# Two transformer layers with linear and biased attention and routed experts

A Trainium2 kernel in Tile, and a series of changes to it. Each change is traced through the code, then its result is given.

The kernel keeps four batches of 1024 tokens in the resident SBUF tile `x` and runs two layers over it. Layer 0 loops over batches with linear attention and an MLP, then a routed expert block; its weight matrices sit in `w0` and its larger working tiles in `p0` and `p0f`. After `l0.close()`, layer 1 runs softmax attention with a distance bias from `p1`, then eight experts and a shared path from `p2`. TensorE writes into a PSUM pool of four one-bank slots and two two-bank slots, Vector and Scalar evacuate them, GpSimd does part of the elementwise work, and Sync and Scalar issue the DMAs. Dependencies tracked per tile and slot release order every engine; no semaphore is written by hand.

## The inputs

The reference program's inputs, by name, type and shape:

~~~text
L0_attn_x: float32 [4, 1024, 128]
L0_attn_norm1_g: float32 [128]
L0_attn_norm1_b: float32 [128]
L0_attn_qkv_w: float32 [384, 128]
L0_attn_proj_w: float32 [128, 128]
L0_attn_proj_b: float32 [128]
L0_attn_norm2_g: float32 [128]
L0_attn_norm2_b: float32 [128]
L0_attn_fc1_w: float32 [512, 128]
L0_attn_fc1_b: float32 [512]
L0_attn_fc2_w: float32 [128, 512]
L0_attn_fc2_b: float32 [128]
L0_ffn_shared_up: float32 [2, 64, 128]
L0_ffn_shared_down: float32 [2, 128, 64]
L0_ffn_routed_up: float32 [16, 64, 128]
L0_ffn_routed_down: float32 [16, 128, 64]
L0_ffn_router_w: float32 [16, 128]
L0_c: float32 [4, 128]
L0_wmod: float32 [128, 768]
L1_attn_ln_gamma: float32 [128]
L1_attn_ln_beta: float32 [128]
L1_attn_Wq: float32 [128, 1024]
L1_attn_Wk: float32 [128, 1024]
L1_attn_Wv: float32 [128, 1024]
L1_attn_Wo: float32 [1024, 128]
L1_ffn_gate_W: float32 [8, 128]
L1_ffn_w1_e: float32 [8, 128, 512]
L1_ffn_w3_e: float32 [8, 128, 512]
L1_ffn_w2_e: float32 [8, 512, 128]
L1_ffn_w1_s: float32 [8, 128, 64]
L1_ffn_w3_s: float32 [8, 128, 64]
L1_ffn_w2_s: float32 [8, 64, 128]
L1_c: float32 [4, 128]
L1_wmod: float32 [128, 768]
~~~

## The kernel

This version passes the check below.

~~~python
from contextlib import ExitStack
import concourse.bass as bass
import concourse.tile as tile
from concourse import mybir
from concourse.masks import make_identity
from concourse._compat import with_exitstack
F32 = mybir.dt.float32
AF = mybir.ActivationFunctionType
ALU = mybir.AluOpType
AX = mybir.AxisListType
PSUM = bass.MemoryType.PSUM
P = 128
B = 4
S = 1024
NT = S // P
D = 128
HEADS0 = 16
DH0 = D // HEADS0
HID0 = 512
R0, K0, E0 = 16, 4, 64
HEADS1, DH1 = 16, 64
PAIRS = HEADS1 // 2
E1, K1, FF1 = 8, 2, 512
NFC = FF1 // P
EPS = 1e-5
EPS_ATTN = 1e-6
BIG = 3.0e38
SPAN = 2 * S - P
@with_exitstack
def two_layers(ctx: ExitStack, tc: tile.TileContext, a: dict, out: bass.AP):
    nc = tc.nc
    const = ctx.enter_context(tc.tile_pool(name="const", bufs=1))
    small = ctx.enter_context(tc.tile_pool(name="small", bufs=2))
    psum = ctx.enter_context(tc.tile_pool(name="psum", bufs=4, space=PSUM))
    def bank(shape):
        return psum.tile(shape, F32, tag="one", name="bank")
    def two_banks():
        return psum.tile([P, S], F32, tag="two", name="two_banks", bufs=2)
    def load(pool, name, shape, src, eng=nc.sync):
        t = pool.tile(shape, F32, name=f"w_{name}")
        eng.dma_start(out=t, in_=src)
        return t
    l0 = ExitStack()
    w0 = l0.enter_context(tc.tile_pool(name="w0", bufs=1))
    cT = [load(w0, f"cT{i}", [D, B], a[f"L{i}_cT"], nc.scalar) for i in range(2)]
    wmod = [None, None]
    wmod[0] = load(w0, "wmod0", [D, 6 * D], a["L0_wmod"], nc.scalar)
    x = const.tile([P, B * NT, D], F32, name="x")
    for b in range(B):
        nc.sync.dma_start(
            out=x[:, b * NT : (b + 1) * NT, :],
            in_=a["L0_attn_x"][b].rearrange("(n p) d -> p n d", p=P),
        )
    def column(name, src):
        return load(const, name, [P, 1], src, nc.scalar)
    def row(name, src):
        return load(w0, name, [P, D], src.to_broadcast([P, D]), nc.scalar)
    g1c = column("g1c", a["L0_attn_norm1_g"])
    b1c = column("b1c", a["L0_attn_norm1_b"])
    wqkvT = load(w0, "wqkvT", [D, 3 * D], a["L0_attn_qkv_wT"], nc.scalar)
    projT = load(w0, "projT", [D, D], a["L0_attn_proj_wT"], nc.scalar)
    projb = row("projb", a["L0_attn_proj_b"])
    g2c = column("g2c", a["L0_attn_norm2_g"])
    b2c = column("b2c", a["L0_attn_norm2_b"])
    fc1T = load(w0, "fc1T", [D, HID0], a["L0_attn_fc1_wT"], nc.scalar)
    fc1b = load(w0, "fc1b", [P, HID0 // P], a["L0_attn_fc1_b"], nc.scalar)
    fc2T = load(w0, "fc2T", [P, HID0 // P, D], a["L0_attn_fc2_wT"].rearrange("(c p) d -> p c d", p=P), nc.scalar)
    fc2b = row("fc2b", a["L0_attn_fc2_b"])
    wmod[1] = load(w0, "wmod1", [D, 6 * D], a["L1_wmod"], nc.scalar)
    routerT = load(w0, "routerT", [D, R0], a["L0_ffn_router_wT"])
    supT = load(w0, "supT", [D, P], a["L0_ffn_shared_upT"])
    sdown = load(w0, "sdown", [P, D], a["L0_ffn_shared_downT"])
    rupT = load(w0, "rupT", [D, R0 * E0], a["L0_ffn_routed_upT"])
    rdown = load(w0, "rdown", [P, R0 * E0 // P, D], a["L0_ffn_routed_downT"].rearrange("(c p) d -> p c d", p=P))
    gamma1 = column("gamma1", a["L1_attn_ln_gamma"])
    beta1 = column("beta1", a["L1_attn_ln_beta"])
    wq = load(const, "wq", [D, HEADS1 * DH1], a["L1_attn_Wq"])
    wk = load(const, "wk", [D, HEADS1 * DH1], a["L1_attn_Wk"])
    wv = load(const, "wv", [D, HEADS1 * DH1], a["L1_attn_Wv"])
    wo = load(const, "wo", [P, PAIRS, D], a["L1_attn_Wo"].rearrange("(c p) d -> p c d", p=P))
    gateT = load(const, "gateT", [D, E1], a["L1_ffn_gate_WT"])
    w1s = load(const, "w1s", [D, 8, FF1 // 8], a["L1_ffn_w1_s"].rearrange("n d f -> d n f"))
    w3s = load(const, "w3s", [D, 8, FF1 // 8], a["L1_ffn_w3_s"].rearrange("n d f -> d n f"))
    w2s = load(const, "w2s", [P, NFC, D], a["L1_ffn_w2_s"].rearrange("(c m) f d -> (m f) c d", m=2))
    w1e = const.tile([D, E1, FF1], F32, name="w1e")
    w3e = const.tile([D, E1, FF1], F32, name="w3e")
    w2e = const.tile([P, E1, NFC, D], F32, name="w2e")
    for e in range(0, E1, 2):
        two = slice(e, e + 2)
        nc.sync.dma_start(out=w1e[:, two, :], in_=a["L1_ffn_w1_e"][two].rearrange("e d f -> d e f"))
        nc.sync.dma_start(out=w3e[:, two, :], in_=a["L1_ffn_w3_e"][two].rearrange("e d f -> d e f"))
        nc.sync.dma_start(
            out=w2e[:, two, :, :].rearrange("p e c d -> p (e c) d"),
            in_=a["L1_ffn_w2_e"][two].rearrange("e (c p) d -> p (e c) d", p=P),
        )
    ident = const.tile([P, P], F32, name="ident")
    make_identity(nc, ident)
    mhalf = const.tile([P, NT], F32, name="mhalf")
    nc.gpsimd.memset(mhalf, -0.5)
    heads = w0.tile([P, D + HEADS0], F32, name="heads")
    nc.gpsimd.memset(heads, 1.0)
    for lo, width in ((0, DH0), (D, 1)):
        blk = heads[:, lo : lo + HEADS0 * width]
        nc.gpsimd.affine_select(
            out=blk, in_=blk, compare_op=ALU.is_ge, fill=0.0, base=0,
            pattern=[[-DH0, HEADS0], [0, width]], channel_multiplier=1,
        )
        nc.gpsimd.affine_select(
            out=blk, in_=blk, compare_op=ALU.is_ge, fill=0.0, base=DH0 - 1,
            pattern=[[DH0, HEADS0], [0, width]], channel_multiplier=-1,
        )
    spread = w0.tile([R0, R0 * E0], F32, name="spread")
    nc.gpsimd.memset(spread, 1.0)
    nc.gpsimd.affine_select(
        out=spread, in_=spread, compare_op=ALU.is_ge, fill=0.0, base=0,
        pattern=[[1, R0 * E0]], channel_multiplier=-E0,
    )
    nc.gpsimd.affine_select(
        out=spread, in_=spread, compare_op=ALU.is_ge, fill=0.0, base=E0 - 1,
        pattern=[[-1, R0 * E0]], channel_multiplier=E0,
    )
    def modulation(i, pool):
        rows = pool.tile([P, B, 4, D], F32, name=f"rows{i}")
        cols = pool.tile([P, 2, B], F32, name=f"cols{i}")
        sc = small.tile([D, B], F32, name="sc")
        nc.scalar.activation(sc, cT[i], AF.Silu)
        for b in range(B):
            scb = small.tile([D, P], F32, name="scb", bufs=2)
            nc.vector.tensor_copy(scb, sc[:, b : b + 1].to_broadcast([D, P]))
            ps = bank([P, 4, D])
            nc.tensor.matmul(ps[:, 0:3, :], lhsT=scb, rhs=wmod[i][:, 0 : 3 * D], start=True, stop=True)
            nc.tensor.matmul(ps[:, 3, :], lhsT=scb, rhs=wmod[i][:, 5 * D : 6 * D], start=True, stop=True)
            nc.vector.tensor_copy(rows[:, b, 0, :], ps[:, 0, :])
            nc.vector.tensor_scalar(rows[:, b, 1, :], ps[:, 1, :], 1.0, None, ALU.add)
            sign = small.tile([P, 2, D], F32, name="sign", bufs=2)
            nc.vector.tensor_scalar(sign, ps[:, 2:4, :], 0.0, 2.0, ALU.is_ge, ALU.mult)
            size = small.tile([P, 2, D], F32, name="size", bufs=2)
            nc.scalar.activation(size, ps[:, 2:4, :], AF.Abs)
            nc.vector.tensor_scalar(size, size, 0.25, None, ALU.max)
            nc.vector.scalar_tensor_tensor(rows[:, b, 2:4, :], sign, -1.0, size, ALU.add, ALU.mult)
        ps = bank([P, 2, B])
        for j in range(2):
            nc.tensor.matmul(ps[:, j, :], lhsT=wmod[i][:, (3 + j) * D : (4 + j) * D], rhs=sc, start=True, stop=True)
        nc.vector.tensor_copy(cols[:, 0, :], ps[:, 0, :])
        nc.vector.tensor_scalar(cols[:, 1, :], ps[:, 1, :], 1.0, None, ALU.add)
        return rows, cols
    def over_tiles(r, n=NT):
        return r.unsqueeze(1).to_broadcast([P, n, D])
    def normalize(dst, src):
        st = small.tile([P, NT, 6], F32, name="st")
        mv = small.tile([P, NT, 2], F32, name="mv")
        for t in range(NT):
            nc.vector.bn_stats(st[:, t, :], src[:, t, :])
            nc.vector.bn_aggr(mv[:, t, :], st[:, t, :])
        rstd = small.tile([P, NT], F32, name="rstd")
        nc.vector.tensor_scalar(rstd, mv[:, :, 1], EPS, None, ALU.add)
        nc.gpsimd.tensor_tensor(rstd, rstd, mhalf, ALU.pow)
        for t in range(NT):
            nc.vector.tensor_scalar(
                dst[:, t, :], src[:, t, :], mv[:, t, 0:1], rstd[:, t : t + 1], ALU.subtract, ALU.mult
            )
    def to_features(dst, src, scale, bias):
        for g in range(NT // 4):
            ps = bank([P, 4, P])
            for t in range(4):
                nc.tensor.transpose(ps[:, t, :], src[:, 4 * g + t, :], ident)
            to = dst[:, g * 512 : (g + 1) * 512].rearrange("p (n t) -> p n t", n=4)
            if g % 2:
                nc.vector.tensor_scalar(to, ps, scale, bias, ALU.mult, ALU.add)
            else:
                nc.scalar.activation(to, ps, AF.Identity, bias=bias, scale=scale)
    def chosen(hT, wT, n, k):
        ps = bank([P, NT, n])
        for t in range(NT):
            nc.tensor.matmul(ps[:, t, :], lhsT=hT[:, t * P : (t + 1) * P], rhs=wT, start=True, stop=True)
        m = small.tile([P, NT], F32, name="m")
        nc.vector.tensor_reduce(m, ps, AX.X, ALU.max)
        e = small.tile([P, NT, n], F32, name="e")
        nc.vector.tensor_tensor(e, ps, m.unsqueeze(2).to_broadcast([P, NT, n]), ALU.subtract)
        nc.scalar.activation(e, e, AF.Exp)
        s = small.tile([P, NT], F32, name="s")
        nc.vector.tensor_reduce(s, e, AX.X, ALU.add)
        nc.vector.reciprocal(s, s)
        w = n + 8 - k
        probs = small.tile([P, NT, w], F32, name="probs")
        nc.gpsimd.memset(probs[:, :, n:w], -1.0)
        nc.vector.tensor_tensor(probs[:, :, 0:n], e, s.unsqueeze(2).to_broadcast([P, NT, n]), ALU.mult)
        top = small.tile([P, NT, 8], F32, name="top")
        for t in range(NT):
            nc.vector.max(top[:, t, :], probs[:, t, 0:n])
        nc.vector.memset(top[:, :, k:8], -1.0)
        rest = small.tile([P, NT, w], F32, name="rest")
        for t in range(NT):
            nc.vector.match_replace(rest[:, t, :], top[:, t, :], probs[:, t, :], 0.0)
        gates = small.tile([P, NT, n], F32, name="gates")
        nc.vector.tensor_tensor(gates, probs[:, :, 0:n], rest[:, :, 0:n], ALU.subtract)
        return gates
    def tiles_of(b):
        return x[:, b * NT : (b + 1) * NT, :]
    rows0, cols0 = modulation(0, w0)
    def act(pool, name, bufs=2):
        return pool.tile([P, NT, D], F32, tag=name, name=name, bufs=bufs)
    def elu1(p0, dst, ps):
        neg = p0.tile(list(ps.shape), F32, tag="neg", name="neg", bufs=3)
        nc.vector.tensor_scalar(neg, ps, 0.0, None, ALU.min)
        nc.scalar.activation(neg, neg, AF.Exp)
        nc.vector.scalar_tensor_tensor(dst, ps, 0.0, neg, ALU.max, ALU.add)
    l0a = ExitStack()
    p0 = l0a.enter_context(tc.tile_pool(name="p0", bufs=2))
    for b in range(B):
        xb = tiles_of(b)
        xn = act(p0, "xn")
        normalize(xn, xb)
        h0 = act(p0, "h0", 1)
        nc.vector.tensor_tensor(h0, xn, over_tiles(rows0[:, b, 1, :]), ALU.mult)
        nc.gpsimd.tensor_tensor(h0, h0, over_tiles(rows0[:, b, 0, :]), ALU.add)
        hn = act(p0, "xn")
        normalize(hn, h0)
        hT = p0.tile([D, S], F32, tag="hT", name="hT")
        to_features(hT, hn, g1c, b1c)
        nc.gpsimd.tensor_tensor(h0, h0, over_tiles(projb), ALU.add)
        qT = p0.tile([D, S], F32, tag="qT", name="qT", bufs=1)
        for g in range(2):
            ps = bank([D, 512])
            nc.tensor.matmul(ps, lhsT=wqkvT[:, 0:D], rhs=hT[:, g * 512 : (g + 1) * 512], start=True, stop=True)
            elu1(p0, qT[:, g * 512 : (g + 1) * 512], ps)
        kv = p0.tile([P, NT, 2 * D + 1], F32, tag="kv", name="kv", bufs=1)
        nc.gpsimd.memset(kv[:, :, 2 * D : 2 * D + 1], 1.0)
        for g in range(NT // 2):
            ps = bank([P, 2, 2 * D])
            for t in range(2):
                tok = slice((2 * g + t) * P, (2 * g + t + 1) * P)
                nc.tensor.matmul(ps[:, t, :], lhsT=hT[:, tok], rhs=wqkvT[:, D : 3 * D], start=True, stop=True)
            elu1(p0, kv[:, 2 * g : 2 * g + 2, 0:D], ps[:, :, 0:D])
            nc.scalar.copy(kv[:, 2 * g : 2 * g + 2, D : 2 * D], ps[:, :, D : 2 * D])
        ps = bank([D, D + 1])
        for t in range(NT):
            nc.tensor.matmul(ps, lhsT=kv[:, t, 0:D], rhs=kv[:, t, D : 2 * D + 1], start=(t == 0), stop=(t == NT - 1))
        kvd = p0.tile([D, D + HEADS0], F32, tag="kvd", name="kvd")
        ksum = small.tile([D, 1], F32, name="ksum")
        nc.scalar.copy(ksum, ps[:, D : D + 1])
        nc.vector.tensor_tensor(kvd[:, 0:D], ps[:, 0:D], heads[:, 0:D], ALU.mult)
        nc.vector.tensor_scalar(kvd[:, D:], heads[:, D:], ksum, None, ALU.mult)
        den = bank([P, NT, HEADS0])
        for t in range(NT):
            nc.tensor.matmul(den[:, t, :], lhsT=qT[:, t * P : (t + 1) * P], rhs=kvd[:, D:], start=True, stop=True)
        z = small.tile([P, NT, HEADS0], F32, name="z")
        nc.vector.tensor_scalar(z, den, EPS_ATTN, None, ALU.add)
        nc.vector.reciprocal(z, z)
        at = act(p0, "xn")
        for g in range(2):
            num = bank([P, 4, D])
            for t in range(4):
                tok = slice((4 * g + t) * P, (4 * g + t + 1) * P)
                nc.tensor.matmul(num[:, t, :], lhsT=qT[:, tok], rhs=kvd[:, 0:D], start=True, stop=True)
            nc.vector.tensor_tensor(
                at[:, 4 * g : 4 * g + 4, :].rearrange("p t (h d) -> p (t h) d", d=DH0),
                num.rearrange("p t (h d) -> p (t h) d", d=DH0),
                z[:, 4 * g : 4 * g + 4, :].rearrange("p t h -> p (t h)").unsqueeze(2).to_broadcast([P, 4 * HEADS0, DH0]),
                ALU.mult,
            )
        atT = p0.tile([D, S], F32, tag="hT", name="atT")
        for g in range(2):
            ps = bank([P, 4, P])
            for t in range(4):
                nc.tensor.transpose(ps[:, t, :], at[:, 4 * g + t, :], ident)
            to = atT[:, g * 512 : (g + 1) * 512].rearrange("p (n t) -> p n t", n=4)
            nc.scalar.copy(to, ps)
        x1 = act(p0, "x1", 1)
        for g in range(2):
            ps = bank([P, 4, D])
            for t in range(4):
                tok = slice((4 * g + t) * P, (4 * g + t + 1) * P)
                nc.tensor.matmul(ps[:, t, :], lhsT=atT[:, tok], rhs=projT, start=True, stop=True)
            nc.vector.tensor_tensor(x1[:, 4 * g : 4 * g + 4, :], ps, h0[:, 4 * g : 4 * g + 4, :], ALU.add)
        xn = act(p0, "xn")
        normalize(xn, x1)
        hT = p0.tile([D, S], F32, tag="hT", name="h2T")
        to_features(hT, xn, g2c, b2c)
        nc.gpsimd.tensor_tensor(x1, x1, over_tiles(fc2b), ALU.add)
        for g in range(2):
            gT = p0.tile([P, HID0 // P, 512], F32, tag="hid", name="gT")
            for f in range(HID0 // P):
                ps = bank([P, 512])
                nc.tensor.matmul(
                    ps, lhsT=fc1T[:, f * P : (f + 1) * P], rhs=hT[:, g * 512 : (g + 1) * 512], start=True, stop=True
                )
                nc.scalar.activation(gT[:, f, :], ps, AF.Gelu, bias=fc1b[:, f : f + 1])
            ps = bank([P, 4, D])
            for t in range(4):
                for f in range(HID0 // P):
                    nc.tensor.matmul(
                        ps[:, t, :], lhsT=gT[:, f, t * P : (t + 1) * P], rhs=fc2T[:, f, :],
                        start=(f == 0), stop=(f == HID0 // P - 1),
                    )
            four = slice(4 * g, 4 * g + 4)
            y = p0.tile([P, 4, D], F32, tag="y", name="y")
            nc.vector.tensor_tensor(y, ps, x1[:, four, :], ALU.add)
            nc.gpsimd.tensor_tensor(y, y, over_tiles(rows0[:, b, 2, :], 4), ALU.mult)
            nc.gpsimd.tensor_tensor(xb[:, four, :], xb[:, four, :], y, ALU.add)
    l0a.close()
    p0 = l0.enter_context(tc.tile_pool(name="p0f", bufs=2))
    NR = R0 * E0 // P
    for b in range(B):
        xb = tiles_of(b)
        xn = act(p0, "xn")
        normalize(xn, xb)
        hT = p0.tile([D, S], F32, tag="hT", name="hT")
        to_features(hT, xn, cols0[:, 1, b : b + 1], cols0[:, 0, b : b + 1])
        gates = chosen(hT, routerT, R0, K0)
        gatesT = p0.tile([R0, S], F32, tag="gatesT", name="gatesT", bufs=1)
        for g in range(2):
            ps = bank([R0, 4, P])
            for t in range(4):
                nc.tensor.transpose(ps[:, t, :], gates[:, 4 * g + t, :], ident)
            nc.vector.tensor_copy(gatesT[:, g * 512 : (g + 1) * 512].rearrange("p (n t) -> p n t", n=4), ps)
        for g in range(2):
            tok = slice(g * 512, (g + 1) * 512)
            hid = p0.tile([P, NR + 1, 512], F32, tag="hid", name="hid")
            for c in range(NR + 1):
                ps = bank([P, 512])
                up = rupT[:, c * P : (c + 1) * P] if c < NR else supT
                nc.tensor.matmul(ps, lhsT=up, rhs=hT[:, tok], start=True, stop=True)
                nc.scalar.activation(hid[:, c, :], ps, AF.Gelu)
                if c < NR:
                    gs = bank([P, 512])
                    nc.tensor.matmul(gs, lhsT=spread[:, c * P : (c + 1) * P], rhs=gatesT[:, tok], start=True, stop=True)
                    nc.vector.tensor_tensor(hid[:, c, :], hid[:, c, :], gs, ALU.mult)
            ps = bank([P, 4, D])
            for t in range(4):
                for c in range(NR + 1):
                    down = rdown[:, c, :] if c < NR else sdown
                    nc.tensor.matmul(
                        ps[:, t, :], lhsT=hid[:, c, t * P : (t + 1) * P], rhs=down, start=(c == 0), stop=(c == NR)
                    )
            four = slice(4 * g, 4 * g + 4)
            y = p0.tile([P, 4, D], F32, tag="y", name="y")
            nc.vector.tensor_tensor(y, ps, over_tiles(rows0[:, b, 3, :], 4), ALU.mult)
            nc.gpsimd.tensor_tensor(xb[:, four, :], xb[:, four, :], y, ALU.add)
    rows1, cols1 = modulation(1, const)
    l0.close()
    with tc.tile_pool(name="p1", bufs=2) as p1:
        dist = p1.tile([P, SPAN], F32, tag="dist", name="dist", bufs=1)
        nc.gpsimd.iota(dist, pattern=[[-1, SPAN]], base=S - P, channel_multiplier=1, allow_small_or_imprecise_dtypes=True)
        nc.vector.scalar_tensor_tensor(dist, dist, -1.0, dist, ALU.mult, ALU.min)
        for b in range(B):
            xb = tiles_of(b)
            h = p1.tile([P, NT, D], F32, tag="h", name="h", bufs=1)
            normalize(h, xb)
            nc.gpsimd.tensor_tensor(h, h, over_tiles(rows1[:, b, 1, :]), ALU.mult)
            nc.gpsimd.tensor_tensor(h, h, over_tiles(rows1[:, b, 0, :]), ALU.add)
            normalize(h, h)
            xnT = p1.tile([D, S], F32, tag="xnT", name="xnT", bufs=1)
            to_features(xnT, h, gamma1, beta1)
            wog = p1.tile([P, PAIRS, D], F32, tag="wog", name="wog", bufs=1)
            nc.gpsimd.tensor_tensor(wog, wo, rows1[:, b, 2, :].unsqueeze(1).to_broadcast([P, PAIRS, D]), ALU.mult)
            for grp in range(PAIRS // 4):
                oT = p1.tile([P, 4, S], F32, tag="oT", name="oT", bufs=1)
                for pp in range(4):
                    pair = 4 * grp + pp
                    cols = slice(pair * P, (pair + 1) * P)
                    qT = p1.tile([P, S], F32, tag="qT", name="qT")
                    kT = p1.tile([P, S], F32, tag="kT", name="kT")
                    for g in range(2):
                        tok = slice(g * 512, (g + 1) * 512)
                        ps = bank([P, 512])
                        nc.tensor.matmul(ps, lhsT=wq[:, cols], rhs=xnT[:, tok], start=True, stop=True)
                        nc.scalar.mul(qT[:, tok], ps, DH1 ** -0.5)
                        ps = bank([P, 512])
                        nc.tensor.matmul(ps, lhsT=wk[:, cols], rhs=xnT[:, tok], start=True, stop=True)
                        nc.vector.tensor_copy(kT[:, tok], ps)
                    v = p1.tile([P, NT, P], F32, tag="v", name="v")
                    for g in range(2):
                        ps = bank([P, 4, P])
                        for t in range(4):
                            tok = slice((4 * g + t) * P, (4 * g + t + 1) * P)
                            nc.tensor.matmul(ps[:, t, :], lhsT=xnT[:, tok], rhs=wv[:, cols], start=True, stop=True)
                        nc.scalar.copy(v[:, 4 * g : 4 * g + 4, :], ps)
                    o = p1.tile([P, NT, P], F32, tag="o", name="o", bufs=1)
                    for j in range(2):
                        hd = slice(j * DH1, (j + 1) * DH1)
                        slope = 2.0 ** (-8.0 / (HEADS1 - (2 * pair + j)))
                        bias = p1.tile([P, SPAN], F32, tag="bias", name="bias")
                        nc.gpsimd.tensor_scalar(bias, dist, slope, 1.0, ALU.mult, ALU.mult)
                        sums = small.tile([P, NT], F32, name="sums")
                        po = bank([P, NT, DH1])
                        for i in range(NT):
                            ps = two_banks()
                            for g in range(2):
                                half = slice(g * 512, (g + 1) * 512)
                                nc.tensor.matmul(
                                    ps[:, half], lhsT=qT[hd, i * P : (i + 1) * P], rhs=kT[hd, half], start=True, stop=True
                                )
                            p = p1.tile([P, S], F32, tag="p", name="p", bufs=3)
                            least = small.tile([P, 1], F32, name="least")
                            c0 = S - P - i * P
                            nc.vector.tensor_tensor_reduce(
                                p, ps, bias[:, c0 : c0 + S], scale=-1.0, scalar=BIG, op0=ALU.add, op1=ALU.min,
                                accum_out=least,
                            )
                            nc.scalar.activation(p, p, AF.Exp, bias=least, scale=-1.0, accum_out=sums[:, i : i + 1])
                            pT = p1.tile([P, NT, P], F32, tag="pT", name="pT")
                            for g in range(2):
                                pt = bank([P, 4, P])
                                for t in range(4):
                                    key = slice((4 * g + t) * P, (4 * g + t + 1) * P)
                                    nc.tensor.transpose(pt[:, t, :], p[:, key], ident)
                                if g:
                                    nc.scalar.copy(pT[:, 4:8, :], pt)
                                else:
                                    nc.vector.tensor_copy(pT[:, 0:4, :], pt)
                            for t in range(NT):
                                nc.tensor.matmul(
                                    po[:, i, :], lhsT=pT[:, t, :], rhs=v[:, t, hd], start=(t == 0), stop=(t == NT - 1)
                                )
                        nc.vector.reciprocal(sums, sums)
                        nc.vector.tensor_tensor(
                            o[:, :, hd], po, sums.unsqueeze(2).to_broadcast([P, NT, DH1]), ALU.mult
                        )
                    for g in range(2):
                        ps = bank([P, 4, P])
                        for t in range(4):
                            nc.tensor.transpose(ps[:, t, :], o[:, 4 * g + t, :], ident)
                        to = oT[:, pp, g * 512 : (g + 1) * 512].rearrange("p (n t) -> p n t", n=4)
                        nc.vector.tensor_copy(to, ps)
                for g in range(2):
                    ps = bank([P, 4, D])
                    for t in range(4):
                        tok = slice((4 * g + t) * P, (4 * g + t + 1) * P)
                        for pp in range(4):
                            nc.tensor.matmul(
                                ps[:, t, :], lhsT=oT[:, pp, tok], rhs=wog[:, 4 * grp + pp, :],
                                start=(pp == 0), stop=(pp == 3),
                            )
                    four = slice(4 * g, 4 * g + 4)
                    nc.vector.tensor_tensor(xb[:, four, :], ps, xb[:, four, :], ALU.add)
    with tc.tile_pool(name="p2", bufs=2) as p2:
        for b in range(B):
            xb = tiles_of(b)
            xn = p2.tile([P, NT, D], F32, tag="xn", name="xn")
            normalize(xn, xb)
            hT = p2.tile([D, S], F32, tag="hT", name="hT")
            to_features(hT, xn, cols1[:, 1, b : b + 1], cols1[:, 0, b : b + 1])
            gates = chosen(hT, gateT, E1, K1)
            nc.vector.tensor_scalar(gates, gates, 0.5, None, ALU.mult)
            for g in range(2):
                tok = slice(g * 512, (g + 1) * 512)
                acc = p2.tile([P, 4, D], F32, tag="acc", name="acc")
                for e in range(-1, E1):
                    w1 = w1s.rearrange("d n f -> d (n f)") if e < 0 else w1e[:, e, :]
                    w3 = w3s.rearrange("d n f -> d (n f)") if e < 0 else w3e[:, e, :]
                    w2 = w2s if e < 0 else w2e[:, e, :, :]
                    hid = p2.tile([P, NFC, 512], F32, tag="hid", name="hid")
                    for f in range(NFC):
                        fc = slice(f * P, (f + 1) * P)
                        p_g = bank([P, 512])
                        nc.tensor.matmul(p_g, lhsT=w1[:, fc], rhs=hT[:, tok], start=True, stop=True)
                        p_u = psum.tile([P, 512], F32, tag="two", name="p_u", bufs=2)
                        nc.tensor.matmul(p_u, lhsT=w3[:, fc], rhs=hT[:, tok], start=True, stop=True)
                        nc.scalar.activation(hid[:, f, :], p_g, AF.Silu)
                        nc.vector.tensor_tensor(hid[:, f, :], hid[:, f, :], p_u, ALU.mult)
                    ps = bank([P, 4, D])
                    for t in range(4):
                        for f in range(NFC):
                            nc.tensor.matmul(
                                ps[:, t, :], lhsT=hid[:, f, t * P : (t + 1) * P], rhs=w2[:, f, :],
                                start=(f == 0), stop=(f == NFC - 1),
                            )
                    if e < 0:
                        nc.vector.tensor_scalar(acc, ps, 0.5 / 8, None, ALU.mult)
                        continue
                    for t in range(4):
                        nc.vector.scalar_tensor_tensor(
                            acc[:, t, :], ps[:, t, :], gates[:, 4 * g + t, e : e + 1], acc[:, t, :], ALU.mult, ALU.add
                        )
                four = slice(4 * g, 4 * g + 4)
                nc.gpsimd.tensor_tensor(acc, acc, over_tiles(rows1[:, b, 3, :], 4), ALU.mult)
                nc.gpsimd.tensor_tensor(acc, acc, xb[:, four, :], ALU.add)
                nc.sync.dma_start(
                    out=out[b].rearrange("(n p) d -> p n d", p=P)[:, four, :], in_=acc
                )
_AS_GIVEN = [
    "L0_attn_x", "L0_wmod", "L1_wmod", "L1_attn_Wq", "L1_attn_Wk", "L1_attn_Wv", "L1_attn_Wo",
    "L1_ffn_w1_e", "L1_ffn_w3_e", "L1_ffn_w2_e", "L1_ffn_w1_s", "L1_ffn_w3_s", "L1_ffn_w2_s",
]
_TRANSPOSED = ["L0_c", "L1_c", "L0_attn_qkv_w", "L0_attn_proj_w", "L0_attn_fc1_w", "L0_attn_fc2_w", "L0_ffn_router_w", "L1_ffn_gate_W"]
_COLUMNS = ["L0_attn_norm1_g", "L0_attn_norm1_b", "L0_attn_norm2_g", "L0_attn_norm2_b", "L1_attn_ln_gamma", "L1_attn_ln_beta"]
_ROWS = ["L0_attn_proj_b", "L0_attn_fc2_b"]
def kernel(**inputs):
    import numpy as _np
    import concourse.bacc as _bacc
    import concourse.tile as _tile
    from concourse import mybir as _mybir
    from concourse.bass_utils import run_bass_kernel_spmd as _run
    i = {k: _np.asarray(v) for k, v in inputs.items()}
    laid = {n: i[n] for n in _AS_GIVEN}
    laid |= {n + "T": i[n].T for n in _TRANSPOSED}
    laid |= {n: i[n].reshape(D, 1) for n in _COLUMNS}
    laid |= {n: i[n].reshape(1, D) for n in _ROWS}
    laid["L0_attn_fc1_b"] = i["L0_attn_fc1_b"].reshape(HID0 // P, P).T
    for n in ("shared", "routed"):
        laid[f"L0_ffn_{n}_upT"] = i[f"L0_ffn_{n}_up"].reshape(-1, D).T
        laid[f"L0_ffn_{n}_downT"] = i[f"L0_ffn_{n}_down"].transpose(0, 2, 1).reshape(-1, D)
    nc = _bacc.Bacc("TRN2", target_bir_lowering=False, num_devices=1)
    arrays, args = {}, {}
    for name, v in laid.items():
        v = _np.ascontiguousarray(v)
        arrays[f"in_{name}_dram"] = v
        args[name] = nc.dram_tensor(f"in_{name}_dram", v.shape, _mybir.dt.from_np(v.dtype), kind="ExternalInput").ap()
    out = nc.dram_tensor("out_0_dram", (B, S, D), F32, kind="ExternalOutput").ap()
    with _tile.TileContext(nc) as tc:
        two_layers(tc, args, out)
    r = _run(nc, [arrays], core_ids=[0])
    return r.results[0]["out_0_dram"]
~~~

## The check

Each version is built for the chip and then run in the instruction-level simulator with its race detector on. The run must end, and the outputs must be finite and agree with the reference within bounds. A version can fail by a data race (a PSUM bank conflict among them), a semaphore race, a deadlock, NaN or inf, wrong values, a read of memory that it has not written, or a refusal by the build. The simulator fills memory that was never written with NaN and refuses most reads of bytes that still belong to an earlier tile. Tile gives a tile its slot at its first write; tiles of one tag take their slots in the order in which the code first writes them, while other ready work may be reordered; a deadlock over slots is found when the kernel is built.

## Change 1, to the kernel above

~~~diff
--- before.py
+++ after.py
@@ -377,45 +377,56 @@
                             nc.tensor.matmul(ps[:, t, :], lhsT=xnT[:, tok], rhs=wv[:, cols], start=True, stop=True)
                         nc.scalar.copy(v[:, 4 * g : 4 * g + 4, :], ps)
                     o = p1.tile([P, NT, P], F32, tag="o", name="o", bufs=1)
+                    def weights(j, i, bias, sums):
+                        hd = slice(j * DH1, (j + 1) * DH1)
+                        ps = two_banks()
+                        for g in range(2):
+                            half = slice(g * 512, (g + 1) * 512)
+                            nc.tensor.matmul(
+                                ps[:, half], lhsT=qT[hd, i * P : (i + 1) * P], rhs=kT[hd, half], start=True, stop=True
+                            )
+                        p = p1.tile([P, S], F32, tag="p", name="p", bufs=3)
+                        least = small.tile([P, 1], F32, name="least", bufs=3)
+                        c0 = S - P - i * P
+                        nc.vector.tensor_tensor_reduce(
+                            p, ps, bias[:, c0 : c0 + S], scale=-1.0, scalar=BIG, op0=ALU.add, op1=ALU.min,
+                            accum_out=least,
+                        )
+                        nc.scalar.activation(p, p, AF.Exp, bias=least, scale=-1.0, accum_out=sums[:, i : i + 1])
+                        return p
+                    def values(j, i, p, po):
+                        hd = slice(j * DH1, (j + 1) * DH1)
+                        pT = p1.tile([P, NT, P], F32, tag="pT", name="pT")
+                        for g in range(2):
+                            pt = bank([P, 4, P])
+                            for t in range(4):
+                                key = slice((4 * g + t) * P, (4 * g + t + 1) * P)
+                                nc.tensor.transpose(pt[:, t, :], p[:, key], ident)
+                            if g:
+                                nc.scalar.copy(pT[:, 4:8, :], pt)
+                            else:
+                                nc.vector.tensor_copy(pT[:, 0:4, :], pt)
+                        for t in range(NT):
+                            nc.tensor.matmul(
+                                po[:, i, :], lhsT=pT[:, t, :], rhs=v[:, t, hd], start=(t == 0), stop=(t == NT - 1)
+                            )
+                    behind = None
                     for j in range(2):
-                        hd = slice(j * DH1, (j + 1) * DH1)
                         slope = 2.0 ** (-8.0 / (HEADS1 - (2 * pair + j)))
                         bias = p1.tile([P, SPAN], F32, tag="bias", name="bias")
                         nc.gpsimd.tensor_scalar(bias, dist, slope, 1.0, ALU.mult, ALU.mult)
                         sums = small.tile([P, NT], F32, name="sums")
                         po = bank([P, NT, DH1])
                         for i in range(NT):
-                            ps = two_banks()
-                            for g in range(2):
-                                half = slice(g * 512, (g + 1) * 512)
-                                nc.tensor.matmul(
-                                    ps[:, half], lhsT=qT[hd, i * P : (i + 1) * P], rhs=kT[hd, half], start=True, stop=True
-                                )
-                            p = p1.tile([P, S], F32, tag="p", name="p", bufs=3)
-                            least = small.tile([P, 1], F32, name="least")
-                            c0 = S - P - i * P
-                            nc.vector.tensor_tensor_reduce(
-                                p, ps, bias[:, c0 : c0 + S], scale=-1.0, scalar=BIG, op0=ALU.add, op1=ALU.min,
-                                accum_out=least,
-                            )
-                            nc.scalar.activation(p, p, AF.Exp, bias=least, scale=-1.0, accum_out=sums[:, i : i + 1])
-                            pT = p1.tile([P, NT, P], F32, tag="pT", name="pT")
-                            for g in range(2):
-                                pt = bank([P, 4, P])
-                                for t in range(4):
-                                    key = slice((4 * g + t) * P, (4 * g + t + 1) * P)
-                                    nc.tensor.transpose(pt[:, t, :], p[:, key], ident)
-                                if g:
-                                    nc.scalar.copy(pT[:, 4:8, :], pt)
-                                else:
-                                    nc.vector.tensor_copy(pT[:, 0:4, :], pt)
-                            for t in range(NT):
-                                nc.tensor.matmul(
-                                    po[:, i, :], lhsT=pT[:, t, :], rhs=v[:, t, hd], start=(t == 0), stop=(t == NT - 1)
-                                )
+                            p = weights(j, i, bias, sums)
+                            if behind is not None:
+                                values(*behind)
+                            behind = (j, i, p, po)
+                        values(*behind)
+                        behind = None
                         nc.vector.reciprocal(sums, sums)
                         nc.vector.tensor_tensor(
-                            o[:, :, hd], po, sums.unsqueeze(2).to_broadcast([P, NT, DH1]), ALU.mult
+                            o[:, :, j * DH1 : (j + 1) * DH1], po, sums.unsqueeze(2).to_broadcast([P, NT, DH1]), ALU.mult
                         )
                     for g in range(2):
                         ps = bank([P, 4, P])
~~~

The change splits the attention inner loop into `weights` and `values`, issues `values` one block behind `weights`, and gives `least` three slots. Two things are to be checked: whether the slots of `p`, `two_banks` and `bank` let block i+1's scores start while block i's `p` awaits its transposes, and whether every block's `values` is issued with its own `p` and `po` before `po` is normalized into `o`.

`two_banks` has 2 slots of two banks and `bank` 4 of one, PSUM's 8 banks. Scores of block i+1 need the slot of block i-1's `ps`, whose one reader, `tensor_tensor_reduce`, waits for its scores, `bias` and the `p` and `least` slots of block i-4, all of which are freed by work issued before it. `p` has 3 slots: block i+1 takes that of block i-2, whose `values` is issued before `weights` of block i. `least` rotates likewise, freed by `AF.Exp`; its third slot costs 32 B per partition, leaving over 67,000 B for the 64,672 B of `p0` and, once `w0` is closed, over 103,000 B for the 100,864 B of `p1`. In `bank`, `po` holds one slot and both `pt` tiles free theirs through the copies into `pT`. No wait points at later work, so block i+1 starts.

Each head makes 8 trips. Trip 0 finds `behind` None, trips 1 to 7 issue `values` for blocks 0 to 6, and the call after the loop issues block 7. The tuple `(j, i, p, po)` carries each block's own tiles. All eight `po` groups, each complete before the next `start`, precede `nc.vector.reciprocal(sums, sums)` and the write of `o`, which depends on them.

Verdict: it passes the check.

Result: the version passed the check.

## Change 2, to the kernel above

~~~diff
--- before.py
+++ after.py
@@ -30,7 +30,7 @@
 def two_layers(ctx: ExitStack, tc: tile.TileContext, a: dict, out: bass.AP):
     nc = tc.nc
     const = ctx.enter_context(tc.tile_pool(name="const", bufs=1))
-    small = ctx.enter_context(tc.tile_pool(name="small", bufs=2))
+    small = ctx.enter_context(tc.tile_pool(name="small", bufs=3))
     psum = ctx.enter_context(tc.tile_pool(name="psum", bufs=4, space=PSUM))
     def bank(shape):
         return psum.tile(shape, F32, tag="one", name="bank")
@@ -119,6 +119,9 @@
         out=spread, in_=spread, compare_op=ALU.is_ge, fill=0.0, base=E0 - 1,
         pattern=[[-1, R0 * E0]], channel_multiplier=E0,
     )
+    dist = const.tile([P, SPAN], F32, name="dist")
+    nc.gpsimd.iota(dist, pattern=[[-1, SPAN]], base=S - P, channel_multiplier=1, allow_small_or_imprecise_dtypes=True)
+    nc.vector.tensor_scalar(dist, dist, 0.0, -1.0, ALU.abs_max, ALU.mult)
     def modulation(i, pool):
         rows = pool.tile([P, B, 4, D], F32, name=f"rows{i}")
         cols = pool.tile([P, 2, B], F32, name=f"cols{i}")
~~~

The change raises the default of `small` to three slots and builds a `dist` tile in `const` during setup, while `p1` keeps its own `dist`. Two things are to be checked: whether `const`, `small`, `w0` and `p0` together fit the SBUF partition during layer 0 attention, and whether `const` and `small` at their new sizes fit beside all tiles of `p1`.

With tiles padded to 32 B per partition, `const` holds 97,056 B as printed: 65,536 for `x`, `w1e`, `w3e` and `w2e`, 8,192 for `rows1`, and 23,328 for the rest. The added `dist` is 1920 fp32, or 7,680 B, giving 104,736. The `small` tags without their own `bufs` take 3,552 B a slot; three slots plus 5,120 for `scb`, `sign` and `size` make 15,776. `w0` is still open with 35,584. Of about 208 KiB (the Trainium skill, "SBUF — State Buffer"), at most 56,896 remain. `p0` needs 64,672: `hid` 16,384, `kv` 8,224, `xn` and `hT` 8,192 each, `neg` 6,144, `kvd` 1,152, and 4,096 each for `h0`, `qT`, `x1` and `y`. It is at least 7,776 B short.

`p1` needs 100,864 B with its own `dist`; beside 104,736 and 15,776 that is 221,376, which also overflows. `ALU.abs_max` is a third fault, an operation trn2's Vector `tensor_scalar` does not take. `p0` is entered before `p1`, and pools are placed before instructions are lowered, so `p0` stops the build first.

Verdict: the build refuses it.

Result: the version was refused by the build.

~~~text
ValueError: Not enough space for pool "p0" with 63.15625 kb per partition, max_allocated=0 in MemoryType.SB. There was 55.40625 kb per partition left
  Pool allocated at kernel.py:212
  line 515, in kernel: two_layers(tc, args, out)
~~~

## Change 3, to the kernel above

~~~diff
--- before.py
+++ after.py
@@ -30,7 +30,7 @@
 def two_layers(ctx: ExitStack, tc: tile.TileContext, a: dict, out: bass.AP):
     nc = tc.nc
     const = ctx.enter_context(tc.tile_pool(name="const", bufs=1))
-    small = ctx.enter_context(tc.tile_pool(name="small", bufs=2))
+    small = ctx.enter_context(tc.tile_pool(name="small", bufs=3))
     psum = ctx.enter_context(tc.tile_pool(name="psum", bufs=4, space=PSUM))
     def bank(shape):
         return psum.tile(shape, F32, tag="one", name="bank")
~~~

The change raises the default slot count of the `small` pool from two to three and leaves every other pool and instruction as printed. Two things are to be checked: whether the larger `small` fits the SBUF partition beside `const` and all tiles of `p1`, and whether it fits beside `const`, `w0` and `p0` during layer 0 attention.

The `small` tags without their own `bufs` take 3,552 B per partition a slot, tiles padded to 32 B; `probs` and `rest` are 640 each, `e`, `gates` and `z` 512 each. Three slots plus 5,120 for `scb`, `sign` and `size` make 15,776, up from 12,224. `const` holds 97,056 and `p1` 100,864, of which `oT` is 16,384 and the two `bias` slots 15,360. The sum is 213,696, above the about 208 KiB usable (the Trainium skill, "SBUF — State Buffer"), so `p1` does not fit, by at least 704 B.

During layer 0 attention `w0` is open with 35,584 B. Beside 97,056 and 15,776 that leaves at most 64,576. `p0` needs 64,672: `hid` 16,384, `kv` 8,224, `xn` and `hT` 8,192 each, `neg` 6,144, `kvd` 1,152, and 4,096 each for `h0`, `qT`, `x1` and `y`. It lacks at least 96 B. `p0 = l0a.enter_context(tc.tile_pool(name="p0", bufs=2))` is entered before `p1`, so the build stops at `p0`, and the overflow of `p1` is never reached.

Verdict: the build refuses it.

Result: the version was refused by the build.

~~~text
ValueError: Not enough space for pool "p0" with 63.15625 kb per partition, max_allocated=0 in MemoryType.SB. There was 62.90625 kb per partition left
  Pool allocated at kernel.py:209
  line 512, in kernel: two_layers(tc, args, out)
~~~

## Change 4, to the kernel above

~~~diff
--- before.py
+++ after.py
@@ -119,6 +119,9 @@
         out=spread, in_=spread, compare_op=ALU.is_ge, fill=0.0, base=E0 - 1,
         pattern=[[-1, R0 * E0]], channel_multiplier=E0,
     )
+    dist = const.tile([P, SPAN], F32, name="dist")
+    nc.gpsimd.iota(dist, pattern=[[-1, SPAN]], base=S - P, channel_multiplier=1, allow_small_or_imprecise_dtypes=True)
+    nc.vector.tensor_scalar(dist, dist, 0.0, -1.0, ALU.abs_max, ALU.mult)
     def modulation(i, pool):
         rows = pool.tile([P, B, 4, D], F32, name=f"rows{i}")
         cols = pool.tile([P, 2, B], F32, name=f"cols{i}")
@@ -135,8 +138,7 @@
             sign = small.tile([P, 2, D], F32, name="sign", bufs=2)
             nc.vector.tensor_scalar(sign, ps[:, 2:4, :], 0.0, 2.0, ALU.is_ge, ALU.mult)
             size = small.tile([P, 2, D], F32, name="size", bufs=2)
-            nc.scalar.activation(size, ps[:, 2:4, :], AF.Abs)
-            nc.vector.tensor_scalar(size, size, 0.25, None, ALU.max)
+            nc.vector.tensor_scalar(size, ps[:, 2:4, :], 0.0, 0.25, ALU.abs_max, ALU.max)
             nc.vector.scalar_tensor_tensor(rows[:, b, 2:4, :], sign, -1.0, size, ALU.add, ALU.mult)
         ps = bank([P, 2, B])
         for j in range(2):
~~~

The change builds a `dist` tile in `const` during setup, keeps the one in `p1`, and computes `size` in `modulation` with one Vector instruction. Two things are to be checked: whether `const` with the added tile fits the SBUF partition beside `small`, `w0` and `p0`, and later beside `small` and `p1`, and whether `ALU.abs_max` followed by `ALU.max` gives `size` its absolute value floored at 0.25.

The new `dist` is SPAN = 1920 fp32, 7,680 B per partition, in a `bufs=1` pool that stays open to the end. It raises `const` from 97,056 to 104,736 B. `small` holds 12,224 and `w0` 35,584, together 152,544. Of about 208 KiB usable (the Trainium skill, "SBUF — State Buffer"), at most 60,448 remain. `p0` needs 64,672: `hid` 16,384, `kv` 8,224, `xn` and `hT` 8,192 each, `neg` 6,144, `kvd` 1,152, and 4,096 each for `h0`, `qT`, `x1` and `y`. It is at least 4,224 B short. Later `p1`, which keeps its own `dist`, needs 100,864; with `const` and `small` that makes 217,824, an overflow too.

For `size`, the larger of |x| and 0 is |x|, and `ALU.max` with 0.25 floors it, so the intended value is right. `ALU.abs_max`, however, is no operation of trn2's Vector `tensor_scalar`, and both new lines use it. Those lines would be refused in lowering, which follows pool placement; `p0`, entered before `p1`, is the first thing that cannot be placed.

Verdict: the build refuses it.

Result: the version was refused by the build.

~~~text
ValueError: Not enough space for pool "p0" with 63.15625 kb per partition, max_allocated=0 in MemoryType.SB. There was 58.875 kb per partition left
  Pool allocated at kernel.py:211
  line 514, in kernel: two_layers(tc, args, out)
~~~
